# Per-language residual adapter with layer norm, over 128 batch rows

A Trainium2 kernel in raw Bass, and a series of changes to it. Each change is traced through the code, then its result is given.

The kernel handles 128 batch rows in eight turns of 16; each row is a 128 x 512 slab kept in one of 16 `x_io` slots, and five engines walk the rows in their own programs, tied together by counting semaphores. PE transposes the row, forms the first product with `w1_all`, transposes the result, and `LAG` rows later forms the second product in one of four `ps_y` banks from `h_high`, `h_low`, `w2_high` and `w2_low`. ACT copies PSUM out, applies the relu, and computes the squared sums and standard deviations; Pool makes `h_low` and adds `beta` and some `b2` rows. DVE adds `x` to the bank, scales by `gamma`, and finishes row t in step t + `NORM_LAG`, which raises `out_ready` and lets PE reuse the bank and the sync queue store the row. The function `seconds_done` tells PE, ACT and Pool which second-product rows belong to which step of the first, middle and last turns.

## The reference

~~~python
import numpy as np
import jax
import jax.numpy as jnp
def _softmax(x, axis=-1):
    return jax.nn.softmax(x, axis=axis)
def _gelu(x):
    return jax.nn.gelu(x, approximate=True)
def _silu(x):
    return jax.nn.silu(x)
def _sigmoid(x):
    return jax.nn.sigmoid(x)
def _layernorm(x, axis=-1, eps=1e-05):
    m = jnp.mean(x, axis=axis, keepdims=True)
    v = jnp.var(x, axis=axis, keepdims=True)
    return (x - m) / jnp.sqrt(v + eps)
def _scatter_add(tgt, idx, src, axis=0):
    return tgt.at[idx].add(src)
def _segment_sum(src, seg, n):
    return jax.ops.segment_sum(src, seg, n)
kernel_name = 'mk_cond_resid_d1_seqx_r2_f48a25'
def setup_inputs(seed: int=0):
    np.random.seed(seed)
    _w = jnp.asarray
    def _rec_inputs():
        import jax
        import jax.numpy as jnp
        _rk = jax.random.key(seed)
        x = -7.109e-05 + 0.9999 * jax.random.normal(jax.random.fold_in(_rk, 1), (128, 128, 512), jnp.float32)
        _lenS = 128 - jax.random.randint(jax.random.fold_in(_rk, 7), (128,), 0, max(1, 128 // 4) + 1, jnp.int32)
        _lenS2 = 128 - jax.random.randint(jax.random.fold_in(_rk, 8), (128,), 0, max(1, 128 // 4) + 1, jnp.int32)
        itok_B_0_8 = jax.random.randint(jax.random.fold_in(_rk, 11), (128,), 0, 9, jnp.int32)
        return (x, itok_B_0_8)
    x, itok_B_0_8 = _rec_inputs()
    def _L0_cond_setup():
        import jax, jax.numpy as jnp
        import numpy as np
        LN_EPS = 1e-05
        key = jax.random.key(seed)
        ks = jax.random.split(key, 8)
        B, S, H, A, L = (32, 1024, 512, 128, 10)
        return {'hidden_states': jax.random.normal(ks[0], (B, S, H), dtype=jnp.float32), 'language_ids': jax.random.randint(ks[1], (B,), 0, L, dtype=jnp.int64), 'W1': jax.random.normal(ks[2], (L, H, A), dtype=jnp.float32) * (1.0 / np.sqrt(H)), 'b1': jnp.zeros((L, A), dtype=jnp.float32), 'W2': jax.random.normal(ks[3], (L, A, H), dtype=jnp.float32) * (1.0 / np.sqrt(A)), 'b2': jnp.zeros((L, H), dtype=jnp.float32), 'gamma': jnp.ones((L, H), dtype=jnp.float32), 'beta': jnp.zeros((L, H), dtype=jnp.float32)}
    _L0_cond_all = _L0_cond_setup()
    _L0_cond_in = {k: v for k, v in _L0_cond_all.items() if k in ('W1', 'b1', 'W2', 'b2', 'gamma', 'beta')}
    del _L0_cond_all
    return {'x': x, 'itok_B_0_8': itok_B_0_8, 'L0_cond_W1': _L0_cond_in['W1'], 'L0_cond_b1': _L0_cond_in['b1'], 'L0_cond_W2': _L0_cond_in['W2'], 'L0_cond_b2': _L0_cond_in['b2'], 'L0_cond_gamma': _L0_cond_in['gamma'], 'L0_cond_beta': _L0_cond_in['beta']}
def reference(x, itok_B_0_8, L0_cond_W1, L0_cond_b1, L0_cond_W2, L0_cond_b2, L0_cond_gamma, L0_cond_beta):
    import jax
    import jax.numpy as jnp
    def _L0_cond_ref(hidden_states, language_ids, W1, b1, W2, b2, gamma, beta):
        import jax, jax.numpy as jnp
        import numpy as np
        LN_EPS = 1e-05
        w1 = W1[language_ids]
        w2 = W2[language_ids]
        h = jnp.einsum('bsh,bha->bsa', hidden_states, w1) + b1[language_ids][:, None, :]
        h = jax.nn.relu(h)
        adapted = jnp.einsum('bsa,bah->bsh', h, w2) + b2[language_ids][:, None, :]
        x = hidden_states + adapted
        mean = jnp.mean(x, axis=-1, keepdims=True)
        var = jnp.mean(jnp.square(x - mean), axis=-1, keepdims=True)
        normed = (x - mean) * jax.lax.rsqrt(var + LN_EPS)
        return normed * gamma[language_ids][:, None, :] + beta[language_ids][:, None, :]
    x = x + _L0_cond_ref(x, itok_B_0_8, L0_cond_W1, L0_cond_b1, L0_cond_W2, L0_cond_b2, L0_cond_gamma, L0_cond_beta)
    return x
_drawn_inputs = setup_inputs
def setup_inputs(seed=0):
    import zlib
    import numpy as np
    out = dict(_drawn_inputs(seed))
    spreads = {'L0_cond_b1': (0.0, 0.1),
     'L0_cond_b2': (0.0, 0.1),
     'L0_cond_gamma': (1.0, 0.2),
     'L0_cond_beta': (0.0, 0.1)}
    factors = {}
    for name, (base, spread) in spreads.items():
        noise = np.random.default_rng([zlib.crc32(name.encode()), seed]).standard_normal(out[name].shape)
        drawn = base * np.exp(spread * noise) if base else spread * noise
        out[name] = jnp.asarray(drawn.astype(out[name].dtype))
    for name, factor in factors.items():
        out[name] = (out[name] * factor).astype(out[name].dtype)
    return out
~~~

## The kernel

This version passes the check below.

~~~python
from contextlib import ExitStack
import concourse.bass as bass
from concourse import mybir
F32 = mybir.dt.float32
F32R = mybir.dt.float32r
BF16 = mybir.dt.bfloat16
I32 = mybir.dt.int32
ALU = mybir.AluOpType
ACT = mybir.ActivationFunctionType
LN_EPS = 1e-5
UNROLL = 16
PAIRS = UNROLL // 2
Y_BANKS = 4
LAG = 4
H_SLOTS = 8
H_T_SLOTS = 4
B2_BY_POOL = (1, 5, 9, 13)
B2_LATE = 2
NORM_LAG = 4
def build(nc, x, ids, w1, b1, w2, b2, gamma, beta, out):
    B, S, H = x.shape
    L, _, A = w1.shape
    C = H // 128
    TURNS = B // UNROLL
    W_CHUNKS = 5
    LC = L // W_CHUNKS
    X_AFTER_W2 = (1, 4)
    assert S == 128 and A == 128 and H == 512 and B % UNROLL == 0 and TURNS > 2
    x_pairs = x.rearrange("(n b) s h -> s n b h", b=2)
    out_pairs = out.rearrange("(n b) s h -> s n b h", b=2)
    with ExitStack() as ctx:
        def sb(name, shape, dt):
            return ctx.enter_context(nc.sbuf_tensor(name, shape, dt))
        def psum(name, shape, dt):
            return ctx.enter_context(nc.psum_tensor(name, shape, dt))
        def sem(name):
            return ctx.enter_context(nc.semaphore(name))
        w1_all = sb("w1_all", [128, L, C, A], F32)
        w2_all = sb("w2_all", [128, L, H], F32)
        w2_high = sb("w2_high", [128, L, H], F32R)
        w2_low = sb("w2_low", [128, L, H], F32R)
        gamma_all = sb("gamma_all", [128, L, H], F32)
        b2_all = sb("b2_all", [128, L, H], F32)
        x_b2 = sb("x_b2", [128, 2, H], F32)
        beta_all = sb("beta_all", [128, L, H], F32)
        b1_all = sb("b1_all", [128, L], F32)
        rows = sb("rows", [3 * L, H], F32)
        cut = sb("cut", [128, 3, H], BF16)
        parts = sb("parts", [128, H], BF16)
        pick_row = sb("pick_row", [128, 3 * L], BF16)
        pick = sb("pick", [128, 3 * L, 128], BF16)
        identity = sb("identity", [128, 128], F32)
        ids_raw = sb("ids_raw", [1, B], I32)
        ids_fix = sb("ids_fix", [1, 2, B], F32)
        lang_ids = sb("lang_ids", [1, B], I32)
        eps = sb("eps", [128, 1], F32)
        x_io = sb("x_io", [128, UNROLL, H], F32)
        x_T = sb("x_T", [128, 2, C, S], F32)
        h_rows = sb("h_rows", [128, 2, A], F32)
        h_T = sb("h_T", [128, H_T_SLOTS, S], F32)
        h_high = sb("h_high", [128, H_SLOTS, S], F32R)
        h_low = sb("h_low", [128, H_SLOTS, S], F32R)
        squares = cut
        row_sum = sb("row_sum", [128, UNROLL], F32)
        mean = sb("mean", [128, UNROLL], F32)
        sq_sum = sb("sq_sum", [128, UNROLL], F32)
        table_load = sb("table_load", [128, 1], F32)
        std = sb("std", [128, UNROLL], F32)
        rstd = sb("rstd", [128, UNROLL], F32)
        ps_T = [psum(f"ps_T{i}", [128, C, S], F32) for i in range(2)]
        ps_h = psum("ps_h", [128, H], F32)
        ps_hT = psum("ps_hT", [128, H], F32)
        ps_y = [psum(f"ps_y{i}", [128, H], F32) for i in range(Y_BANKS)]
        s_ids = sem("s_ids")
        s_b1 = sem("s_b1")
        s_rows = sem("s_rows")
        s_b2 = sem("s_b2")
        x_b2_ready = sem("x_b2_ready")
        s_w1 = sem("s_w1")
        s_w2 = [sem(f"s_w2_{n}") for n in range(W_CHUNKS)]
        w2_high_ready = sem("w2_high_ready")
        w2_low_ready = sem("w2_low_ready")
        x_loaded = [sem(f"x_loaded{i}") for i in range(PAIRS)]
        ids_step = sem("ids_step")
        ids_ready = sem("ids_ready")
        set_ready = sem("set_ready")
        parts_zero = sem("parts_zero")
        identity_ready = sem("identity_ready")
        pick_step = sem("pick_step")
        pick_ready = sem("pick_ready")
        cut_step = sem("cut_step")
        parts_ready = sem("parts_ready")
        spread = sem("spread")
        spread_act = sem("spread_act")
        spread_dve = sem("spread_dve")
        x_beta_ready = sem("x_beta_ready")
        x_turned = sem("x_turned")
        x_T_ready = sem("x_T_ready")
        h_summed = sem("h_summed")
        h_rows_ready = sem("h_rows_ready")
        h_turned = sem("h_turned")
        h_high_ready = sem("h_high_ready")
        h_T_ready = sem("h_T_ready")
        h_low_ready = sem("h_low_ready")
        adapted = sem("adapted")
        y_ready = sem("y_ready")
        squared = sem("squared")
        scaled = sem("scaled")
        out_ready = sem("out_ready")
        mean_ready = sem("mean_ready")
        std_ready = sem("std_ready")
        rstd_ready = sem("rstd_ready")
        stored = [sem(f"stored{i}") for i in range(PAIRS)]
        block = ctx.enter_context(nc.Block())
        def langs_of(engine, t, n):
            return nc.values_load_multi_w_load_instructions(
                lang_ids[0:1, bass.ds(t, n)], engines=[engine.engine], min_val=0, max_val=L - 1,
                skip_runtime_bounds_check_because="VectorE keeps lang_ids within the tables")[1]
        def seconds_done(j, first, last):
            if j < 0:
                return 0 if first else j - LAG + 1
            if first:
                return max(0, j - LAG + 1)
            if last:
                return min(j, j - LAG + 1 + (j + 1) // (UNROLL // (LAG - 1)))
            return j - LAG + 1
        def seconds(j, first, last):
            return range(seconds_done(j - 1, first, last), seconds_done(j, first, last))
        LEFT = B - seconds_done(UNROLL - 1, False, True) - (TURNS - 1) * UNROLL
        LEFT_NORMS = B - seconds_done(UNROLL - 2, False, True) - (TURNS - 1) * UNROLL
        def spread_to(n):
            return (gamma_all if n < L else beta_all)[:, n % L, :]
        def b2_by_pool(j, first):
            return j in B2_BY_POOL[B2_LATE if first else 0:]
        def b2_slot(j):
            return B2_BY_POOL.index(j) % 2
        def b2_count(i, j):
            return i * len(B2_BY_POOL) + B2_BY_POOL.index(j) + 1 - B2_LATE
        def w2_chunk(table, n):
            return table[:, n * LC:(n + 1) * LC, :]
        def of_lang(table, lang):
            return table[:, bass.ds(lang, 1), :].rearrange("p o h -> p (o h)")
        def all_turns(engine, turn):
            turn(0, True, False)
            with engine.Fori(1, TURNS - 1) as i:
                turn(i, False, False)
            turn(TURNS - 1, False, True)
        @block.sync
        def _(sp):
            sp.dma_start(ids_raw[:, :], ids.rearrange("(a b) -> a b", a=1)).then_inc(s_ids, 16)
            for k, table in enumerate((b2, gamma, beta)):
                sp.dma_start(rows[k * L:(k + 1) * L, :], table).then_inc(s_rows, 16)
            def first_x(k):
                sp.dma_start(x_io[:, 2 * k:2 * k + 2, :], x_pairs[:, k, :, :]).then_inc(x_loaded[k], 16)
            def load_w2(n):
                sp.dma_start(w2_chunk(w2_all, n), w2[n * LC:(n + 1) * LC].rearrange("l a h -> a l h"))\
                    .then_inc(s_w2[n], 16)
            first_x(0)
            for n in range(W_CHUNKS):
                langs = slice(n * LC, (n + 1) * LC)
                sp.dma_start(w1_all[:, langs, :, :], w1[langs].rearrange("l (c p) a -> p l c a", p=128)).then_inc(s_w1, 16)
                if n == 1:
                    sp.wait_ge(parts_zero, 1)
                    for k in range(3):
                        sp.wait_ge(cut_step, 2 * k + 1)
                        sp.dma_start(parts[32 * k:32 * k + 3 * L, :], cut[0:3 * L, k, :]).then_inc(parts_ready, 16)
            first_x(1)
            for n in range(W_CHUNKS):
                load_w2(n)
                if n in X_AFTER_W2:
                    first_x(2 + X_AFTER_W2.index(n))
            for k in range(2 + len(X_AFTER_W2), PAIRS):
                first_x(k)
            sp.dma_start(b2_all[:, :, :], b2.partition_broadcast(128)).then_inc(s_b2, 16)
            def store_pair(i, k):
                sp.wait_ge(out_ready, i * UNROLL + 2 * k + 2)
                sp.dma_start(out_pairs[:, bass.ds(i * PAIRS + k, 1), :, :].rearrange("s o b h -> s (o b) h"),
                             x_io[:, 2 * k:2 * k + 2, :]).then_inc(stored[k], 16)
            def load_pair(i, k):
                sp.wait_ge(stored[k], 16 * i)
                sp.dma_start(x_io[:, 2 * k:2 * k + 2, :],
                             x_pairs[:, bass.ds(i * PAIRS + k, 1), :, :].rearrange("s o b h -> s (o b) h"))\
                    .then_inc(x_loaded[k], 16)
            def turn(i, first, last):
                for k in range(PAIRS):
                    if last and k == PAIRS - 1:
                        for b in range(2):
                            sp.wait_ge(out_ready, B - 1 + b)
                            sp.dma_start(out[B - 2 + b], x_io[:, UNROLL - 2 + b, :]).then_inc(stored[k], 16)
                        continue
                    store_pair(i, k)
                    if k == 0 and not first:
                        load_pair(i, PAIRS - 1)
                    elif k > 0 and not last:
                        load_pair(i + 1, k - 1)
            all_turns(sp, turn)
            for k in range(PAIRS):
                sp.wait_ge(stored[k], 16 * (TURNS + (k == PAIRS - 1)))
        @block.gpsimd
        def _(pool):
            nc.gpsimd.memset(parts[:, :], 0.0).then_inc(parts_zero, 1)
            nc.gpsimd.memset(identity[:, :], 0.0).then_inc(set_ready, 1)
            nc.gpsimd.memset(pick_row[:, :], 0.0).then_inc(set_ready, 1)
            nc.gpsimd.memset(eps[:, :], LN_EPS).then_inc(set_ready, 1)
            pool.wait_ge(set_ready, 3)
            for g in range(3):
                nc.gpsimd.affine_select(out=pick_row[:, :], in_=pick_row[:, :], compare_op=ALU.not_equal, fill=1.0,
                                        base=-32 * g, pattern=[[-1, 3 * L]], channel_multiplier=1).then_inc(pick_step, 1)
                pool.wait_ge(pick_step, g + 1)
            nc.gpsimd.affine_select(out=identity[:, :], in_=identity[:, :], compare_op=ALU.not_equal, fill=1.0,
                                    base=0, pattern=[[-1, 128]], channel_multiplier=1).then_inc(identity_ready, 1)
            def low_h(t, j):
                pool.wait_ge(h_high_ready, t + 1)
                pool.wait_ge(h_T_ready, t + 1)
                nc.gpsimd.tensor_tensor(h_low[:, j % H_SLOTS, :], h_T[:, j % H_T_SLOTS, :],
                                        h_high[:, j % H_SLOTS, :].bitcast(F32), ALU.subtract).then_inc(h_low_ready, 1)
            pool.wait_ge(ids_ready, 1)
            pool.wait_ge(spread_act, L)
            pool.wait_ge(spread_dve, L)
            def add_beta(t, j, lang):
                pool.wait_ge(y_ready, t + 1)
                nc.gpsimd.tensor_tensor(x_io[:, j, :], x_io[:, j, :], of_lang(beta_all, lang), ALU.add)\
                    .then_inc(x_beta_ready, 1)
            def add_b2(t, j, lang, fresh):
                if not fresh:
                    pool.wait_ge(y_ready, t - 7)
                nc.gpsimd.tensor_tensor(x_b2[:, b2_slot(j), :], x_io[:, j, :], of_lang(b2_all, lang), ALU.add)\
                    .then_inc(x_b2_ready, 1)
            def turn(i, first, last):
                behind = 0 if first else LAG + 1
                langs = langs_of(pool, i * UNROLL - behind, UNROLL - 1 + behind)
                for j in range(UNROLL):
                    t = i * UNROLL + j
                    if not (first and j == 0):
                        low_h(t - 1, (j - 1) % UNROLL)
                    if b2_by_pool(j - 1, first):
                        if first:
                            pool.wait_ge(s_b2, 16)
                        add_b2(t - 1, j - 1, langs[j - 1 + behind], first)
                    for u in seconds(j - 1, first, last):
                        add_beta(i * UNROLL + u, u % UNROLL, langs[u + behind])
            all_turns(pool, turn)
            low_h(B - 1, UNROLL - 1)
            langs = langs_of(pool, B - LEFT_NORMS, LEFT_NORMS)
            for k in range(LEFT_NORMS, 0, -1):
                add_beta(B - k, UNROLL - k, langs[LEFT_NORMS - k])
        @block.scalar
        def _(act):
            act.dma_start(b1_all[:, :], b1.rearrange("l a -> a l"), allow_slow_non_contiguous=True).then_inc(s_b1, 16)
            act.wait_ge(set_ready, 3)
            nc.scalar.activation(table_load[:, :], eps[:, :], ACT.Sqrt, bias=eps[:, 0:1])
            act.wait_ge(pick_step, 3)
            for k in (1, 2, 0):
                nc.scalar.copy(pick[:, k * L:(k + 1) * L, :],
                               pick_row[:, k * L:(k + 1) * L].unsqueeze(2).broadcast_to([128, L, 128])).then_inc(pick_ready, 1)
            act.wait_ge(ids_ready, 1)
            first_langs = langs_of(act, 0, UNROLL - 1)
            for n in range(0, 2 * L, 2):
                act.wait_ge(spread, n + 1)
                nc.scalar.copy(spread_to(n), ps_y[n % Y_BANKS][:, :]).then_inc(spread_act, 1)
            def copy_x_T(t, j, fresh):
                act.wait_ge(x_turned, t + 1)
                if not fresh:
                    act.wait_ge(h_summed, t - 1)
                nc.scalar.copy(x_T[:, j % 2, :, :], ps_T[j % 2][:, :, :]).then_inc(x_T_ready, 1)
            def copy_h(t, j):
                act.wait_ge(h_summed, t + 1)
                nc.scalar.copy(h_rows[:, j % 2, :], ps_h[:, 0:A]).then_inc(h_rows_ready, 1)
            def relu(t, j, lang, fresh):
                act.wait_ge(h_turned, t + 1)
                if not (fresh and j < H_SLOTS):
                    act.wait_ge(adapted, t - H_SLOTS + 1)
                if not (fresh and j < H_T_SLOTS):
                    act.wait_ge(h_low_ready, t - H_T_SLOTS + 1)
                bias = b1_all[:, bass.ds(lang, 1)]
                nc.scalar.activation(h_high[:, j % H_SLOTS, :], ps_hT[:, 0:S], ACT.Relu, bias=bias).then_inc(h_high_ready, 1)
                nc.scalar.activation(h_T[:, j % H_T_SLOTS, :], ps_hT[:, 0:S], ACT.Relu, bias=bias).then_inc(h_T_ready, 1)
            def square(t, j):
                act.wait_ge(y_ready, t + 1)
                nc.scalar.activation(squares[:, j % 2, :], ps_y[j % Y_BANKS][:, :], ACT.Square, scale=-float(H),
                                     bias=row_sum[:, j:j + 1], accum_out=sq_sum[:, j:j + 1]).then_inc(squared, 1)
            def root(t, j):
                act.wait_ge(squared, t + 1)
                nc.scalar.activation(std[:, j - 1:j + 1], sq_sum[:, j - 1:j + 1], ACT.Sqrt, scale=float(H) ** -3,
                                     bias=eps[:, 0:1]).then_inc(std_ready, 1)
            def turn(i, first, last):
                behind = 0 if first else 1
                langs = first_langs if first else langs_of(act, i * UNROLL - behind, UNROLL - 1 + behind)
                for j in range(UNROLL):
                    t = i * UNROLL + j
                    if not (first and j == 0):
                        relu(t - 1, (j - 1) % UNROLL, langs[j - 1 + behind], first)
                    if not (last and j == UNROLL - 1):
                        copy_x_T(t + 1, (j + 1) % UNROLL, first and j < 1)
                    copy_h(t, j)
                    for u in seconds(j - 1, first, last):
                        norm_sums(i * UNROLL + u, u % UNROLL)
            def norm_sums(t, j):
                square(t, j)
                if j % 2 == 1:
                    root(t, j)
            act.wait_ge(s_b1, 16)
            copy_x_T(0, 0, True)
            all_turns(act, turn)
            relu(B - 1, UNROLL - 1, langs_of(act, B - 1, 1)[0], False)
            for k in range(LEFT_NORMS, 0, -1):
                norm_sums(B - k, UNROLL - k)
        @block.tensor
        def _(pe):
            def turn_x(t, i, j):
                if j % 2 == 0:
                    pe.wait_ge(x_loaded[j // 2], 16 * (i + 1))
                for c in range(C):
                    last = nc.tensor.transpose(ps_T[j % 2][:, c, :], x_io[:, j, c * 128:(c + 1) * 128], identity[:, :])
                last.then_inc(x_turned, 1)
            def first_product(t, j, lang):
                pe.wait_ge(x_T_ready, t + 1)
                for c in range(C):
                    last = nc.tensor.matmul(ps_h[:, 0:A], x_T[:, j % 2, c, :],
                                            w1_all[:, bass.ds(lang, 1), c, :].rearrange("p o a -> p (o a)"),
                                            start=(c == 0), stop=(c == C - 1))
                last.then_inc(h_summed, 1)
            def turn_h(t, j):
                pe.wait_ge(h_rows_ready, t + 1)
                nc.tensor.transpose(ps_hT[:, 0:S], h_rows[:, j % 2, :], identity[:, :]).then_inc(h_turned, 1)
            def second_product(t, j, lang, fresh, early):
                h = j % H_SLOTS
                if not fresh:
                    pe.wait_ge(out_ready, t - Y_BANKS + 1)
                bank = ps_y[j % Y_BANKS][:, :]
                with_b2 = not b2_by_pool(j, early)
                if with_b2:
                    nc.tensor.matmul(bank, of_lang(pick, lang), parts[:, :], start=True, stop=False)
                pe.wait_ge(h_high_ready, t + 1)
                nc.tensor.matmul(bank, h_high[:, h, :], of_lang(w2_high, lang), start=not with_b2, stop=False)
                nc.tensor.matmul(bank, h_high[:, h, :], of_lang(w2_low, lang), start=False, stop=False)
                pe.wait_ge(h_low_ready, t + 1)
                nc.tensor.matmul(bank, h_low[:, h, :], of_lang(w2_high, lang), start=False, stop=True)\
                    .then_inc(adapted, 1)
            def turn(i, first, last):
                behind = 0 if first else LAG
                langs = first_langs if first else langs_of(pe, i * UNROLL - behind, UNROLL + behind)
                for j in range(UNROLL):
                    t = i * UNROLL + j
                    early = first and j <= LAG
                    if not early:
                        turn_h(t - 1, (j - 1) % UNROLL)
                    if not (last and j == UNROLL - 1):
                        turn_x(t + 1, i + (j + 1) // UNROLL, (j + 1) % UNROLL)
                    if early and j > 0:
                        turn_h(t - 1, (j - 1) % UNROLL)
                    first_product(t, j, langs[j + behind])
                    if first and j == LAG:
                        pe.wait_ge(pick_ready, 3)
                        pe.wait_ge(spread_act, L)
                        pe.wait_ge(spread_dve, L)
                        pe.wait_ge(w2_low_ready, W_CHUNKS)
                    for u in seconds(j, first, last):
                        second_product(i * UNROLL + u, u % UNROLL, langs[u + behind], first and u < Y_BANKS, first)
            pe.wait_ge(identity_ready, 1)
            turn_x(0, 0, 0)
            pe.wait_ge(ids_ready, 1)
            first_langs = langs_of(pe, 0, UNROLL)
            pe.wait_ge(parts_ready, 48)
            pe.wait_ge(pick_ready, 1)
            for n in range(2 * L):
                if n == L:
                    pe.wait_ge(pick_ready, 2)
                if n >= Y_BANKS:
                    pe.wait_ge(spread_dve if n % 2 else spread_act, (n - Y_BANKS) // 2 + 1)
                nc.tensor.matmul(ps_y[n % Y_BANKS][:, :], pick[:, L + n, :], parts[:, :], start=True, stop=True)\
                    .then_inc(spread, 1)
            pe.wait_ge(s_w1, 16 * W_CHUNKS)
            all_turns(pe, turn)
            turn_h(B - 1, UNROLL - 1)
            langs = langs_of(pe, B - LEFT, LEFT)
            for k in range(LEFT, 0, -1):
                second_product(B - k, UNROLL - k, langs[LEFT - k], False, False)
        @block.vector
        def _(dve):
            dve.wait_ge(s_ids, 16)
            nc.vector.tensor_scalar(ids_fix[:, 0, :], ids_raw[:, :], 0.0, float(L), ALU.is_lt, ALU.mult).then_inc(ids_step, 1)
            dve.wait_ge(ids_step, 1)
            nc.vector.tensor_tensor(ids_fix[:, 1, :], ids_raw[:, :], ids_fix[:, 0, :], ALU.add).then_inc(ids_step, 1)
            dve.wait_ge(ids_step, 2)
            nc.vector.tensor_scalar(lang_ids[:, :], ids_fix[:, 1, :], 0.0, float(L - 1), ALU.max, ALU.min).then_inc(ids_ready, 1)
            dve.wait_ge(s_rows, 3 * 16)
            nc.vector.tensor_copy(cut[0:3 * L, 0, :], rows[:, :]).then_inc(cut_step, 1)
            dve.wait_ge(cut_step, 1)
            nc.vector.tensor_tensor(rows[:, :], rows[:, :], cut[0:3 * L, 0, :], ALU.subtract).then_inc(cut_step, 1)
            dve.wait_ge(cut_step, 2)
            nc.vector.tensor_copy(cut[0:3 * L, 1, :], rows[:, :]).then_inc(cut_step, 1)
            dve.wait_ge(cut_step, 3)
            nc.vector.tensor_tensor(rows[:, :], rows[:, :], cut[0:3 * L, 1, :], ALU.subtract).then_inc(cut_step, 1)
            dve.wait_ge(cut_step, 4)
            nc.vector.tensor_copy(cut[0:3 * L, 2, :], rows[:, :]).then_inc(cut_step, 1)
            for n in range(1, 2 * L, 2):
                dve.wait_ge(spread, n + 1)
                nc.vector.tensor_copy(spread_to(n), ps_y[n % Y_BANKS][:, :]).then_inc(spread_dve, 1)
            dve.wait_ge(spread_act, L)
            dve.wait_ge(spread_dve, L)
            for n in range(W_CHUNKS):
                dve.wait_ge(s_w2[n], 16)
                nc.vector.tensor_copy(w2_chunk(w2_high, n), w2_chunk(w2_all, n)).then_inc(w2_high_ready, 1)
                dve.wait_ge(w2_high_ready, n + 1)
                nc.vector.tensor_tensor(w2_chunk(w2_low, n), w2_chunk(w2_all, n), w2_chunk(w2_high, n).bitcast(F32),
                                        ALU.subtract).then_inc(w2_low_ready, 1)
            dve.wait_ge(ids_ready, 1)
            def add_x(t, i, j, early):
                dve.wait_ge(adapted, t + 1)
                x_rows = x_io[:, j, :]
                if b2_by_pool(j, early):
                    dve.wait_ge(x_b2_ready, b2_count(i, j))
                    x_rows = x_b2[:, b2_slot(j), :]
                bank = ps_y[j % Y_BANKS][:, :]
                nc.vector.scalar_tensor_tensor(bank, bank, 1.0, x_rows, ALU.mult, ALU.add,
                                               accum_out=row_sum[:, j:j + 1]).then_inc(y_ready, 1)
            def means(t, j):
                dve.wait_ge(y_ready, t + 1)
                nc.vector.tensor_scalar(mean[:, j - 1:j + 1], row_sum[:, j - 1:j + 1], 1.0 / H, None, ALU.mult)\
                    .then_inc(mean_ready, 1)
            def invert(q, j):
                dve.wait_ge(std_ready, q + 1)
                nc.vector.reciprocal(rstd[:, j:j + 2], std[:, j:j + 2]).then_inc(rstd_ready, 1)
            def scale(t, q, j, lang):
                if j % 2 == 0:
                    dve.wait_ge(mean_ready, q + 1)
                dve.wait_ge(squared, t + 1)
                bank = ps_y[j % Y_BANKS][:, :]
                nc.vector.scalar_tensor_tensor(bank, bank, mean[:, j:j + 1], of_lang(gamma_all, lang),
                                               ALU.subtract, ALU.mult).then_inc(scaled, 1)
            def finish(t, q, j):
                if j % 2 == 0:
                    dve.wait_ge(rstd_ready, q + 1)
                dve.wait_ge(scaled, t + 1)
                dve.wait_ge(x_beta_ready, t + 1)
                nc.vector.scalar_tensor_tensor(x_io[:, j, :], ps_y[j % Y_BANKS][:, :], rstd[:, j:j + 1],
                                               x_io[:, j, :], ALU.mult, ALU.add).then_inc(out_ready, 1)
            def step(i, j, langs, has_norm, has_means, has_sum, early=False):
                t = i * UNROLL + j
                late = (j - NORM_LAG) % UNROLL
                q = (i + (j - NORM_LAG) // UNROLL) * PAIRS + late // 2
                if has_norm:
                    if late % 2 == 0:
                        last_pair = not has_means and late == UNROLL - 2
                        if not last_pair:
                            invert(q, late)
                        for b in range(2):
                            scale(t - NORM_LAG + b, q, late + b, langs[b])
                        if last_pair:
                            invert(q, late)
                    finish(t - NORM_LAG, q, late)
                if has_means and j % 2 == 1:
                    means(t - 2, (j - 2) % UNROLL)
                if has_sum:
                    add_x(t - 1, i + (j - 1) // UNROLL, (j - 1) % UNROLL, early)
            def turn(i, first, last):
                behind = 0 if first else NORM_LAG
                langs = langs_of(dve, i * UNROLL - behind, UNROLL - NORM_LAG + behind)
                for j in range(UNROLL):
                    has_norm = not (first and j < NORM_LAG)
                    step(i, j, langs[j - NORM_LAG + behind:] if has_norm else None, has_norm,
                         not (first and j < 2), not (first and j == 0), first)
            all_turns(dve, turn)
            langs = langs_of(dve, B - NORM_LAG, NORM_LAG)
            for j in range(NORM_LAG):
                step(TURNS, j, langs[j:], True, j == 1, j == 0)
INPUTS = ["x", "itok_B_0_8", "L0_cond_W1", "L0_cond_b1", "L0_cond_W2", "L0_cond_b2", "L0_cond_gamma", "L0_cond_beta"]
def kernel(**inputs):
    import numpy as np
    import concourse.bacc as bacc
    from concourse.bass_utils import run_bass_kernel_spmd
    nc = bacc.Bacc("TRN2", target_bir_lowering=False, num_devices=1)
    arrays, args = {}, []
    for name in INPUTS:
        a = np.ascontiguousarray(inputs[name])
        arrays[f"in_{name}"] = a
        args.append(nc.dram_tensor(f"in_{name}", a.shape, mybir.dt.from_np(a.dtype), kind="ExternalInput").ap())
    out = nc.dram_tensor("out", inputs["x"].shape, F32, kind="ExternalOutput").ap()
    build(nc, *args, out)
    return run_bass_kernel_spmd(nc, [arrays], core_ids=[0]).results[0]["out"]
~~~

## The check

Each version is built for the chip and then run in the instruction-level simulator with its race detector on. The run must end, and the outputs must be finite and agree with the reference within bounds. A version can fail by a data race (a PSUM bank conflict among them), a semaphore race, a deadlock, NaN or inf, wrong values, a read of memory that it has not written, or a refusal by the build. The simulator fills memory that was never written with NaN and refuses most reads of bytes that still belong to an earlier tile.

## Change 1, to the kernel above

~~~diff
--- before.py
+++ after.py
@@ -11,7 +11,7 @@
 UNROLL = 16
 PAIRS = UNROLL // 2
 Y_BANKS = 4
-LAG = 4
+LAG = 5
 H_SLOTS = 8
 H_T_SLOTS = 4
 B2_BY_POOL = (1, 5, 9, 13)
~~~

The change raises `LAG` from 4 to 5, so before the last turn each second product and the norm work behind it trail the first product by one more row. Two things are to be checked: whether `seconds_done`, `LEFT`, `LEFT_NORMS` and the `langs` offsets still cover every row exactly once, and whether the waits on `out_ready`, `adapted` and `y_ready` can all be met in each engine's program order.

`seconds_done(15, True, False)` is 11, so the first turn issues rows 0 to 10, starting at j = 5, where `j == LAG` takes the `w2_low_ready` wait. A later turn starts at -5, which is row 11 of the turn before, and a middle turn ends at 11. In the last turn `UNROLL // (LAG - 1)` is 4, extra rows come at j = 3, 7, 11 and 15, and the count reaches 15, so `LEFT` is 1 and `LEFT_NORMS` is 16 - 13 = 3. PE loads languages from 5 rows back and Pool from 6, and `u + behind` starts at 0 in both. Every row is served once.

Take row 20. Its `second_product` asks `out_ready` 17, `finish` of row 16, in DVE's step 20; `add_x` of row 20 stands later, in step 21. That `finish` needs `root` of row 17, in ACT's step 23, with `y_ready` 18 from DVE's step 18. ACT's step 23 needs `adapted` 15, from PE's step 19, and the first product of row 23. Before that product PE issues second products only up to row 17, which ask `out_ready` 14, given in DVE's step 17. No wait points forward.

Verdict: it passes the check.

Result: the version passed the check.

## Change 2, to the kernel above

~~~diff
--- before.py
+++ after.py
@@ -12,10 +12,12 @@
 PAIRS = UNROLL // 2
 Y_BANKS = 4
 LAG = 4
-H_SLOTS = 8
+START_LAG = 5
+H_SLOTS = 16
 H_T_SLOTS = 4
 B2_BY_POOL = (1, 5, 9, 13)
 B2_LATE = 2
+W2_SLOTS = 3
 NORM_LAG = 4
 def build(nc, x, ids, w1, b1, w2, b2, gamma, beta, out):
     B, S, H = x.shape
@@ -24,7 +26,8 @@
     TURNS = B // UNROLL
     W_CHUNKS = 5
     LC = L // W_CHUNKS
-    X_AFTER_W2 = (1, 4)
+    X_AFTER_W2 = (1, 3)
+    HIGH_BY_DVE, HIGH_BY_POOL, HIGH_BY_ACT = (0, 2, 3, 4), (1,), ()
     assert S == 128 and A == 128 and H == 512 and B % UNROLL == 0 and TURNS > 2
     x_pairs = x.rearrange("(n b) s h -> s n b h", b=2)
     out_pairs = out.rearrange("(n b) s h -> s n b h", b=2)
@@ -36,7 +39,7 @@
         def sem(name):
             return ctx.enter_context(nc.semaphore(name))
         w1_all = sb("w1_all", [128, L, C, A], F32)
-        w2_all = sb("w2_all", [128, L, H], F32)
+        w2_stage = sb("w2_stage", [128, W2_SLOTS, LC, H], F32)
         w2_high = sb("w2_high", [128, L, H], F32R)
         w2_low = sb("w2_low", [128, L, H], F32R)
         gamma_all = sb("gamma_all", [128, L, H], F32)
@@ -78,7 +81,7 @@
         x_b2_ready = sem("x_b2_ready")
         s_w1 = sem("s_w1")
         s_w2 = [sem(f"s_w2_{n}") for n in range(W_CHUNKS)]
-        w2_high_ready = sem("w2_high_ready")
+        w2_high_ready = [sem(f"w2_high_ready{n}") for n in range(W_CHUNKS)]
         w2_low_ready = sem("w2_low_ready")
         x_loaded = [sem(f"x_loaded{i}") for i in range(PAIRS)]
         ids_step = sem("ids_step")
@@ -120,7 +123,7 @@
             if j < 0:
                 return 0 if first else j - LAG + 1
             if first:
-                return max(0, j - LAG + 1)
+                return max(0, min(j - LAG, (j - START_LAG) * 3 // 2) + 1)
             if last:
                 return min(j, j - LAG + 1 + (j + 1) // (UNROLL // (LAG - 1)))
             return j - LAG + 1
@@ -153,7 +156,9 @@
             def first_x(k):
                 sp.dma_start(x_io[:, 2 * k:2 * k + 2, :], x_pairs[:, k, :, :]).then_inc(x_loaded[k], 16)
             def load_w2(n):
-                sp.dma_start(w2_chunk(w2_all, n), w2[n * LC:(n + 1) * LC].rearrange("l a h -> a l h"))\
+                if n >= W2_SLOTS:
+                    sp.wait_ge(w2_low_ready, n - W2_SLOTS + 1)
+                sp.dma_start(w2_stage[:, n % W2_SLOTS, :, :], w2[n * LC:(n + 1) * LC].rearrange("l a h -> a l h"))\
                     .then_inc(s_w2[n], 16)
             first_x(0)
             for n in range(W_CHUNKS):
@@ -215,6 +220,9 @@
                 nc.gpsimd.tensor_tensor(h_low[:, j % H_SLOTS, :], h_T[:, j % H_T_SLOTS, :],
                                         h_high[:, j % H_SLOTS, :].bitcast(F32), ALU.subtract).then_inc(h_low_ready, 1)
             pool.wait_ge(ids_ready, 1)
+            for n in HIGH_BY_POOL:
+                pool.wait_ge(s_w2[n], 16)
+                nc.gpsimd.tensor_copy(w2_chunk(w2_high, n), w2_stage[:, n % W2_SLOTS, :, :]).then_inc(w2_high_ready[n], 1)
             pool.wait_ge(spread_act, L)
             pool.wait_ge(spread_dve, L)
             def add_beta(t, j, lang):
@@ -268,7 +276,7 @@
                 nc.scalar.copy(h_rows[:, j % 2, :], ps_h[:, 0:A]).then_inc(h_rows_ready, 1)
             def relu(t, j, lang, fresh):
                 act.wait_ge(h_turned, t + 1)
-                if not (fresh and j < H_SLOTS):
+                if not fresh:
                     act.wait_ge(adapted, t - H_SLOTS + 1)
                 if not (fresh and j < H_T_SLOTS):
                     act.wait_ge(h_low_ready, t - H_T_SLOTS + 1)
@@ -293,8 +301,13 @@
                     if not (last and j == UNROLL - 1):
                         copy_x_T(t + 1, (j + 1) % UNROLL, first and j < 1)
                     copy_h(t, j)
+                    if first and j + 1 in HIGH_BY_ACT:
+                        high_w2(j + 1)
                     for u in seconds(j - 1, first, last):
                         norm_sums(i * UNROLL + u, u % UNROLL)
+            def high_w2(n):
+                act.wait_ge(s_w2[n], 16)
+                nc.scalar.copy(w2_chunk(w2_high, n), w2_stage[:, n % W2_SLOTS, :, :]).then_inc(w2_high_ready[n], 1)
             def norm_sums(t, j):
                 square(t, j)
                 if j % 2 == 1:
@@ -342,7 +355,7 @@
                 langs = first_langs if first else langs_of(pe, i * UNROLL - behind, UNROLL + behind)
                 for j in range(UNROLL):
                     t = i * UNROLL + j
-                    early = first and j <= LAG
+                    early = first and j <= START_LAG
                     if not early:
                         turn_h(t - 1, (j - 1) % UNROLL)
                     if not (last and j == UNROLL - 1):
@@ -350,10 +363,9 @@
                     if early and j > 0:
                         turn_h(t - 1, (j - 1) % UNROLL)
                     first_product(t, j, langs[j + behind])
-                    if first and j == LAG:
-                        pe.wait_ge(pick_ready, 3)
-                        pe.wait_ge(spread_act, L)
-                        pe.wait_ge(spread_dve, L)
+                    if first and j == START_LAG:
+                        for n in range(W_CHUNKS):
+                            pe.wait_ge(w2_high_ready[n], 1)
                         pe.wait_ge(w2_low_ready, W_CHUNKS)
                     for u in seconds(j, first, last):
                         second_product(i * UNROLL + u, u % UNROLL, langs[u + behind], first and u < Y_BANKS, first)
@@ -371,6 +383,9 @@
                 nc.tensor.matmul(ps_y[n % Y_BANKS][:, :], pick[:, L + n, :], parts[:, :], start=True, stop=True)\
                     .then_inc(spread, 1)
             pe.wait_ge(s_w1, 16 * W_CHUNKS)
+            pe.wait_ge(spread_act, L)
+            pe.wait_ge(spread_dve, L)
+            pe.wait_ge(pick_ready, 3)
             all_turns(pe, turn)
             turn_h(B - 1, UNROLL - 1)
             langs = langs_of(pe, B - LEFT, LEFT)
@@ -400,10 +415,11 @@
             dve.wait_ge(spread_act, L)
             dve.wait_ge(spread_dve, L)
             for n in range(W_CHUNKS):
-                dve.wait_ge(s_w2[n], 16)
-                nc.vector.tensor_copy(w2_chunk(w2_high, n), w2_chunk(w2_all, n)).then_inc(w2_high_ready, 1)
-                dve.wait_ge(w2_high_ready, n + 1)
-                nc.vector.tensor_tensor(w2_chunk(w2_low, n), w2_chunk(w2_all, n), w2_chunk(w2_high, n).bitcast(F32),
+                if n in HIGH_BY_DVE:
+                    dve.wait_ge(s_w2[n], 16)
+                    nc.vector.tensor_copy(w2_chunk(w2_high, n), w2_stage[:, n % W2_SLOTS, :, :]).then_inc(w2_high_ready[n], 1)
+                dve.wait_ge(w2_high_ready[n], 1)
+                nc.vector.tensor_tensor(w2_chunk(w2_low, n), w2_stage[:, n % W2_SLOTS, :, :], w2_chunk(w2_high, n).bitcast(F32),
                                         ALU.subtract).then_inc(w2_low_ready, 1)
             dve.wait_ge(ids_ready, 1)
             def add_x(t, i, j, early):
~~~

The change stages `w2` through three `w2_stage` slots, gives Pool one `w2_high` chunk, doubles `H_SLOTS`, and starts second products at `START_LAG`. Two things are to be checked: whether `load_w2` refills a `w2_stage` slot only after every engine has finished reading it, and whether the `w2_low_ready` wait on the sync queue can be met without anything that is queued behind it.

`load_w2` refills slot 0 for chunk 3 after `w2_low_ready` reaches 1, and slot 1 for chunk 4 after it reaches 2. DVE raises that count by its subtractions, in chunk order on a strict FIFO queue. Each subtraction reads `w2_stage` and starts only after `w2_high_ready[n]` is 1, which the copy into `w2_high` raises on completion: DVE's copy for chunk 0, Pool's for chunk 1. So a slot's copy and its subtraction have both ended before the refill.

The wait for 1 stands behind loads 0, 1 and 2, `first_x(0)`, the `w1` loads and the three `parts` transfers. DVE's loop over chunks comes before its `all_turns` and needs the 20 spread copies, fed by `parts_ready` 48 and `x_loaded[0]`, and `s_w2[0]`. Count 2 also needs Pool's copy, fed by `ids_ready` and `s_w2[1]`. None of these is queued behind the waits, so both are met.

In the first turn `seconds_done(4, ...)` is 0 and `seconds_done(5, ...)` is 1, so the first `second_product` follows PE's waits at `START_LAG`.

Verdict: it passes the check.

Result: the version passed the check.

## Change 3, on top of change 2

~~~diff
--- before.py
+++ after.py
@@ -11,7 +11,7 @@
 UNROLL = 16
 PAIRS = UNROLL // 2
 Y_BANKS = 4
-LAG = 4
+LAG = 3
 START_LAG = 5
 H_SLOTS = 16
 H_T_SLOTS = 4
@@ -276,7 +276,7 @@
                 nc.scalar.copy(h_rows[:, j % 2, :], ps_h[:, 0:A]).then_inc(h_rows_ready, 1)
             def relu(t, j, lang, fresh):
                 act.wait_ge(h_turned, t + 1)
-                if not fresh:
+                if not (fresh and j < H_SLOTS):
                     act.wait_ge(adapted, t - H_SLOTS + 1)
                 if not (fresh and j < H_T_SLOTS):
                     act.wait_ge(h_low_ready, t - H_T_SLOTS + 1)
@@ -301,13 +301,8 @@
                     if not (last and j == UNROLL - 1):
                         copy_x_T(t + 1, (j + 1) % UNROLL, first and j < 1)
                     copy_h(t, j)
-                    if first and j + 1 in HIGH_BY_ACT:
-                        high_w2(j + 1)
                     for u in seconds(j - 1, first, last):
                         norm_sums(i * UNROLL + u, u % UNROLL)
-            def high_w2(n):
-                act.wait_ge(s_w2[n], 16)
-                nc.scalar.copy(w2_chunk(w2_high, n), w2_stage[:, n % W2_SLOTS, :, :]).then_inc(w2_high_ready[n], 1)
             def norm_sums(t, j):
                 square(t, j)
                 if j % 2 == 1:
@@ -458,13 +453,9 @@
                 q = (i + (j - NORM_LAG) // UNROLL) * PAIRS + late // 2
                 if has_norm:
                     if late % 2 == 0:
-                        last_pair = not has_means and late == UNROLL - 2
-                        if not last_pair:
-                            invert(q, late)
                         for b in range(2):
                             scale(t - NORM_LAG + b, q, late + b, langs[b])
-                        if last_pair:
-                            invert(q, late)
+                        invert(q, late)
                     finish(t - NORM_LAG, q, late)
                 if has_means and j % 2 == 1:
                     means(t - 2, (j - 2) % UNROLL)
~~~

The change lowers `LAG` to 3, removes the unused `high_w2`, limits the `adapted` wait in `relu` by `H_SLOTS`, and always runs `invert` after the pair's `scale` calls. Two things are to be checked: whether `seconds_done` hands every row on once between first, middle and last turns with `LAG` below `START_LAG`, and whether `rstd` is ready before each `finish` reads it.

In the first turn `min(j - LAG, (j - START_LAG) * 3 // 2) + 1` is clipped to 0 through j = 4. It then gives 1, 2, 4, 5, 7, 8, 9 for j = 5 to 11 and rises by one to 13 at j = 15, so rows 0 to 12 are issued, two at a time at j = 7 and 9. The next turn starts at `seconds_done(-1, ...)` = -3, which is row 13, and a middle turn ends at 13 again. In the last turn `UNROLL // (LAG - 1)` is 8, extra rows come at j = 7 and 15, and the count ends at 15. `LEFT` is 1 and `LEFT_NORMS` is 16 - 13 = 3, so no row is lost or repeated.

`invert` now follows both `scale` calls, but it still precedes `finish` in the same step. The even row's `finish` waits for `rstd_ready` at `q + 1`, which that `invert` raises; the odd row's `finish` comes one step later on DVE, behind the same wait. `invert` itself needs `std_ready`, from `root` on ACT, which waits for `squared` and for nothing that `scale` raises.

Verdict: it passes the check.

Result: the version passed the check.

## Change 4, on top of change 2

~~~diff
--- before.py
+++ after.py
@@ -123,7 +123,7 @@
             if j < 0:
                 return 0 if first else j - LAG + 1
             if first:
-                return max(0, min(j - LAG, (j - START_LAG) * 3 // 2) + 1)
+                return max(0, j - LAG + 1)
             if last:
                 return min(j, j - LAG + 1 + (j + 1) // (UNROLL // (LAG - 1)))
             return j - LAG + 1
@@ -458,13 +458,9 @@
                 q = (i + (j - NORM_LAG) // UNROLL) * PAIRS + late // 2
                 if has_norm:
                     if late % 2 == 0:
-                        last_pair = not has_means and late == UNROLL - 2
-                        if not last_pair:
-                            invert(q, late)
                         for b in range(2):
                             scale(t - NORM_LAG + b, q, late + b, langs[b])
-                        if last_pair:
-                            invert(q, late)
+                        invert(q, late)
                     finish(t - NORM_LAG, q, late)
                 if has_means and j % 2 == 1:
                     means(t - 2, (j - 2) % UNROLL)
~~~

The change restores the plain `LAG` formula for the first turn in `seconds_done` and always runs `invert` after the pair's two `scale` calls. Two things are to be checked: whether `rstd` is written before `finish` reads it for every pair, and whether every `second_product` of the first turn follows the waits on `w2_high_ready` and `w2_low_ready` at `START_LAG`.

`invert` raises `rstd_ready`, and the even row's `finish` waits for it at `q + 1` in the same step; the odd row's `finish` is one step later on DVE, behind that wait. `root` waits for no `scale`, so `rstd` is in time for every pair.

`seconds_done(4, True, False)` is now `max(0, 4 - 4 + 1)` = 1, while `seconds_done(3, True, False)` is 0. At j = 4 PE therefore issues `second_product` of row 0. The waits on each `w2_high_ready[n]` and on `w2_low_ready` stand under `if first and j == START_LAG`, and `START_LAG` is 5, one step later.

The waits PE has taken by then include `s_w1`, `spread_act`, `spread_dve`, `pick_ready` and, inside the call, `h_high_ready`. `spread_dve` at 10 orders PE behind DVE's program only through its spread copies. DVE's copies into `w2_high` for chunks 0, 2, 3 and 4 follow those, and no wait of PE covers them. The matmul into `ps_y0` reads `of_lang(w2_high, lang)` at a register-held language. It is PE's first read of the table, and it is unordered with DVE's writes, chunk 3 among them, so it races with the one whose chunk holds its language.

Verdict: it fails with a data race.

Result: the version failed with a data race.

~~~text
RaceCondition: Single-core race (core 0)
READ(w2_high) without proper synchronization with prior op WRITE(w2_high) which is DVE instruction #24, but this READ is only synchronized with DVE instructions through #18.
Prior Instruction I-4845 : DVE TensorCopy wait:S[s_w2_3]>=16 out=[dt.float32r@w2_high_set+3072:[[5120, 128], [1, 1024]]] in=[dt.float32@w2_stage_set:[[3072, 128], [1, 1024]]]  update:S[w2_high_ready3]++1
Current Instruction I-2344 :  PE Matmult out=[dt.float32@ps_y0_set:[[512, 128], [1, 512]]] in=[dt.float32r@w2_high_set:R[PE_tmp_2342][[5120, 128], [1, 512]], dt.float32r@h_high_set:[[2048, 128], [1, 128]]] start_tensor_calc=False stop_tensor_calc=False tile_size=(128, 128) tile_position=(0, 0) 
~~~

## Change 5, on top of change 2

~~~diff
--- before.py
+++ after.py
@@ -355,7 +355,7 @@
                 langs = first_langs if first else langs_of(pe, i * UNROLL - behind, UNROLL + behind)
                 for j in range(UNROLL):
                     t = i * UNROLL + j
-                    early = first and j <= START_LAG
+                    early = first and j <= LAG
                     if not early:
                         turn_h(t - 1, (j - 1) % UNROLL)
                     if not (last and j == UNROLL - 1):
@@ -363,9 +363,10 @@
                     if early and j > 0:
                         turn_h(t - 1, (j - 1) % UNROLL)
                     first_product(t, j, langs[j + behind])
-                    if first and j == START_LAG:
-                        for n in range(W_CHUNKS):
-                            pe.wait_ge(w2_high_ready[n], 1)
+                    if first and j == LAG:
+                        pe.wait_ge(pick_ready, 3)
+                        pe.wait_ge(spread_act, L)
+                        pe.wait_ge(spread_dve, L)
                         pe.wait_ge(w2_low_ready, W_CHUNKS)
                     for u in seconds(j, first, last):
                         second_product(i * UNROLL + u, u % UNROLL, langs[u + behind], first and u < Y_BANKS, first)
@@ -441,7 +442,7 @@
             def scale(t, q, j, lang):
                 if j % 2 == 0:
                     dve.wait_ge(mean_ready, q + 1)
-                dve.wait_ge(squared, t + 1)
+                    dve.wait_ge(squared, t + 2)
                 bank = ps_y[j % Y_BANKS][:, :]
                 nc.vector.scalar_tensor_tensor(bank, bank, mean[:, j:j + 1], of_lang(gamma_all, lang),
                                                ALU.subtract, ALU.mult).then_inc(scaled, 1)
@@ -458,13 +459,9 @@
                 q = (i + (j - NORM_LAG) // UNROLL) * PAIRS + late // 2
                 if has_norm:
                     if late % 2 == 0:
-                        last_pair = not has_means and late == UNROLL - 2
-                        if not last_pair:
-                            invert(q, late)
+                        invert(q, late)
                         for b in range(2):
-                            scale(t - NORM_LAG + b, q, late + b, langs[b])
-                        if last_pair:
-                            invert(q, late)
+                            scale(t - NORM_LAG, q, late + b, langs[b])
                     finish(t - NORM_LAG, q, late)
                 if has_means and j % 2 == 1:
                     means(t - 2, (j - 2) % UNROLL)
~~~

The change moves PE's first-turn waits to step `LAG`, drops its direct waits on `w2_high_ready`, and gives `scale` one `squared` wait per pair with `invert` first. Two things are to be checked: whether `w2_low_ready` at `W_CHUNKS` also orders every write of `w2_high` before PE reads it, and whether the odd row's `scale` runs only after `square` has read its bank.

DVE's loop runs five subtractions into `w2_low`, each behind `dve.wait_ge(w2_high_ready[n], 1)`. That semaphore is raised by the copy that writes chunk n of `w2_high`: DVE's for chunks 0, 2, 3 and 4, Pool's for chunk 1. `w2_low_ready` at 5 needs all five subtractions complete, so all five copies are complete too. PE takes this wait at j = 4, and `seconds_done` gives 0 at j = 4 and 1 at j = 5, so PE's first read of `w2_high` follows it. The loop needs nothing from PE's turns, so PE's stop at j = 4 does not hold it back.

For a pair whose even row is t, `scale` on the even row waits for `squared` at t + 2, and the odd call follows on DVE. ACT squares rows in order on a strict FIFO queue, so that count means row t + 1 has been read from its bank. `invert` ahead of the pair needs `std_ready` from `root`, whose inputs are `add_x` results two and three steps old. No `scaled` count of this pair feeds them, so both rows are safe and no wait is circular.

Verdict: it passes the check.

Result: the version passed the check.

## Change 6, on top of change 5

~~~diff
--- before.py
+++ after.py
@@ -11,7 +11,7 @@
 UNROLL = 16
 PAIRS = UNROLL // 2
 Y_BANKS = 4
-LAG = 4
+LAG = 3
 START_LAG = 5
 H_SLOTS = 16
 H_T_SLOTS = 4
@@ -355,7 +355,7 @@
                 langs = first_langs if first else langs_of(pe, i * UNROLL - behind, UNROLL + behind)
                 for j in range(UNROLL):
                     t = i * UNROLL + j
-                    early = first and j <= LAG
+                    early = first and j <= START_LAG
                     if not early:
                         turn_h(t - 1, (j - 1) % UNROLL)
                     if not (last and j == UNROLL - 1):
@@ -363,10 +363,9 @@
                     if early and j > 0:
                         turn_h(t - 1, (j - 1) % UNROLL)
                     first_product(t, j, langs[j + behind])
-                    if first and j == LAG:
-                        pe.wait_ge(pick_ready, 3)
-                        pe.wait_ge(spread_act, L)
-                        pe.wait_ge(spread_dve, L)
+                    if first and j == START_LAG:
+                        for n in range(W_CHUNKS):
+                            pe.wait_ge(w2_high_ready[n], 1)
                         pe.wait_ge(w2_low_ready, W_CHUNKS)
                     for u in seconds(j, first, last):
                         second_product(i * UNROLL + u, u % UNROLL, langs[u + behind], first and u < Y_BANKS, first)
~~~

The change lowers `LAG` to 3 and moves PE's first-turn waits and its `early` test to `START_LAG`, waiting there on each `w2_high_ready` and on `w2_low_ready`. Two things are to be checked: whether no `second_product` is issued before those waits, and whether `seconds_done`, `LEFT` and `LEFT_NORMS` cover every row once at the new `LAG`.

With `LAG` 3 and `START_LAG` 5, `min(j - LAG, (j - START_LAG) * 3 // 2) + 1` is -1 at j = 4, clipped to 0, and 1 at j = 5. The first `second_product` is row 0 at j = 5, and the waits under `if first and j == START_LAG` stand ahead of it in that step. Each `w2_high_ready[n]` gets one increment, from DVE for chunks 0, 2, 3 and 4 and from Pool for chunk 1; `w2_low_ready` gets five from DVE. These come before any row work on both engines. The waits on `spread_act`, `spread_dve` and `pick_ready` remain ahead of `all_turns(pe, turn)`.

The first turn's count ends at `min(12, 15) + 1` = 13, so rows 0 to 12 are issued. A later turn opens at -3, row 13 of the turn before, and a middle turn closes at 13. In the last turn the term `(j + 1) // 8` adds a row at j = 7 and j = 15, giving 13 at j = 14 and 15 at j = 15. `LEFT` is 1 for PE; `LEFT_NORMS` is 3 for ACT and Pool. Each row is taken once.

Verdict: it passes the check.

Result: the version passed the check.

## Change 7, on top of change 5

~~~diff
--- before.py
+++ after.py
@@ -355,7 +355,7 @@
                 langs = first_langs if first else langs_of(pe, i * UNROLL - behind, UNROLL + behind)
                 for j in range(UNROLL):
                     t = i * UNROLL + j
-                    early = first and j <= LAG
+                    early = first and j <= START_LAG
                     if not early:
                         turn_h(t - 1, (j - 1) % UNROLL)
                     if not (last and j == UNROLL - 1):
@@ -384,9 +384,6 @@
                 nc.tensor.matmul(ps_y[n % Y_BANKS][:, :], pick[:, L + n, :], parts[:, :], start=True, stop=True)\
                     .then_inc(spread, 1)
             pe.wait_ge(s_w1, 16 * W_CHUNKS)
-            pe.wait_ge(spread_act, L)
-            pe.wait_ge(spread_dve, L)
-            pe.wait_ge(pick_ready, 3)
             all_turns(pe, turn)
             turn_h(B - 1, UNROLL - 1)
             langs = langs_of(pe, B - LEFT, LEFT)
@@ -442,7 +439,7 @@
             def scale(t, q, j, lang):
                 if j % 2 == 0:
                     dve.wait_ge(mean_ready, q + 1)
-                    dve.wait_ge(squared, t + 2)
+                dve.wait_ge(squared, t + 1)
                 bank = ps_y[j % Y_BANKS][:, :]
                 nc.vector.scalar_tensor_tensor(bank, bank, mean[:, j:j + 1], of_lang(gamma_all, lang),
                                                ALU.subtract, ALU.mult).then_inc(scaled, 1)
@@ -459,9 +456,9 @@
                 q = (i + (j - NORM_LAG) // UNROLL) * PAIRS + late // 2
                 if has_norm:
                     if late % 2 == 0:
+                        for b in range(2):
+                            scale(t - NORM_LAG + b, q, late + b, langs[b])
                         invert(q, late)
-                        for b in range(2):
-                            scale(t - NORM_LAG, q, late + b, langs[b])
                     finish(t - NORM_LAG, q, late)
                 if has_means and j % 2 == 1:
                     means(t - 2, (j - 2) % UNROLL)
~~~

The change removes PE's `spread_act`, `spread_dve` and `pick_ready` waits before `all_turns`, extends `early` to `START_LAG`, restores per-row `squared` waits, and runs `invert` after `scale`. Two things are to be checked: whether the waits left at step `LAG` precede every later use of `pick` and `ps_y`, and whether `rstd` is written before `finish` reads it for each pair.

After the spread loop PE writes only `ps_T`, `ps_h` and `ps_hT` in `turn_x`, `first_product` and `turn_h`. `pick` and `ps_y` come back only in `second_product`. `seconds_done` is 0 through j = 4 and 1 at j = 5, so the first such call is row 0 at j = 5. At j = 4, under `if first and j == LAG`, PE waits for `pick_ready` 3, `spread_act` 10, `spread_dve` 10 and `w2_low_ready` 5. The first covers all three copies into `pick`, the next two all 20 reads of the spread banks, and the last all of `w2_low` and, through `w2_high_ready[n]` on DVE, `w2_high`. Extending `early` to 5 only puts `turn_x` of row 6 before `turn_h` of row 4.

Each `scale` again waits for `squared` at its own row plus 1, with `t - NORM_LAG + b` passed. `invert` then runs before `finish` in the same step, and the even row's `finish` waits for `rstd_ready` at `q + 1`. The odd row's `finish` is one step later on DVE, behind that wait, so `rstd` is written first for every pair.

Verdict: it passes the check.

Result: the version passed the check.
